# A change to a kernel

A Trainium2 kernel in raw Bass. Each change is traced through the code before it is run; then its result is given, and at the end why.

## The inputs

The reference program's inputs, by name, type and shape:

~~~text
x: float32 [6250, 128]
src: int32 [206250]
dst: int32 [206250]
edge_type_9: int32 [206250]
L0_gnn_W: float32 [128, 128]
L0_gnn_b: float32 [128]
L1_gnn_W_msg: float32 [128, 128]
L1_gnn_b_msg: float32 [128]
L1_gnn_edge_embed: float32 [9, 128]
L1_gnn_W_ih: float32 [384, 128]
L1_gnn_W_hh: float32 [384, 128]
L1_gnn_b_ih: float32 [384]
L1_gnn_b_hh: float32 [384]
~~~

## The kernel

This version passes the check below. Parts that the changes do not touch are left out, as marked.

~~~python
import numpy as np
# ... lines 2 to 8 stand in the diff
N, D, E, TYPES = 6250, 128, 206250, 9
LO = 125
BLOCKS = N // LO
EPS = 1e-5
P = slice(0, LO)
CB = 2
CH = CB * LO
CHUNKS = N // CH
WIN = 2
CHWIN = LO
EDGES_MAX = 128
EDGE = 3 * EDGES_MAX
TA, TB = 3, 3
SLOTS = BLOCKS + TB
WCOLS = WIN * SLOTS
BATCH = 25
BATCHES = CHWIN // BATCH
BANKW = 4
UNIT = 2 * BANKW
UNITS = (CHWIN + UNIT - 1) // UNIT
HOTS = 3
AHEAD = 3
# ... lines 31 to 43 stand in the diff
TBATCH = 10
ON_ACT = 2
# ... lines 46 to 54 stand in the diff
load0_0 load0_1 load0_2 load0_3 load1_0 load1_1 load1_2 load1_3
mismatch flag_sum flag_set v_chain
# ... lines 57 to 62 left out
class Chain:
    def __init__(self, eng, sem):
        self.eng, self.sem, self.base, self.k = eng, sem, 0, 0
    def did(self, ins):
        ins.then_inc(self.sem, 1)
        self.k += 1
        return ins
    def wait(self, but=0):
        self.eng.wait_ge(self.sem, self.base + self.k - but)
    def wait_to(self, k):
        self.eng.wait_ge(self.sem, self.base + k)
    @contextmanager
    def loop(self, i, times, steps):
        before = self.base + self.k
        self.base, self.k = before + steps * i, 0
        yield
        assert self.k == steps, (self.k, steps)
        self.base, self.k = before + steps * times, 0
def over_tiles(eng, body, chain=None, steps=0):
# ... lines 82 to 88 left out
def positive(eng, sem, value):
    if not isinstance(value, int) or value > 0:
        eng.wait_ge(sem, value)
def spread(a, shape):
    return a.unsqueeze(2).broadcast_to(shape)
def gnn(nc, x, edges, dst, dst_heads, w0t, b0, wmt, bm, emb, wiht, whht, bih, bhh, out):
    ctx = ExitStack()
    sems = {name: ctx.enter_context(nc.semaphore(name)) for name in SEMAPHORES}
    def sem(name):
        return sems[name]
    def sb(name, shape, dt):
        return ctx.enter_context(nc.sbuf_tensor(name, shape, dt))
    def dram(name, shape, dt):
        return nc.dram_tensor(name, shape, dt).ap()
    with ctx:
# ... lines 104 to 108 left out
        x_sb = sb("x_sb", [128, BLOCKS, D], F32)
# ... lines 110 to 112 left out
        TW = BLOCKS * 2 * D
        tabs = [sb(f"tab{k}", [128, TW], F16) for k in range(2)]
# ... lines 115 to 127 left out
        mch_s = sb("mch_s", [128, 2, 1 + WIN, CHWIN, TB], F16)
        iota_w = sb("iota_w", [128, WCOLS], F16)
        iota_lo = sb("iota_lo", [128, 128], F16)
        iota_t = sb("iota_t", [128, 1 + WIN, TB], F16)
        ident = sb("ident", [128, 128], F32)
        identh = sb("identh", [128, 128], F16)
# ... lines 134 to 143 stand in the diff
        row_i = sb("row_i", [128, CHUNKS], I32)
        run0 = sb("run0", [128, CHUNKS + 1], F32)
        run1 = sb("run1", [128, CHUNKS], F32)
        run_i = sb("run_i", [128, CHUNKS], I32)
# ... lines 148 to 157 left out
        c0 = sb("c0", [128, BLOCKS], F32)
        epst = sb("epst", [128, 1], F32)
        w0_sb = sb("w0_sb", [128, D], F32)
        b0_sb = sb("b0_sb", [128, D], F32)
        wm_sb = sb("wm_sb", [128, D], F32)
        bm_sb = sb("bm_sb", [128, D], F32)
        wih_sb = sb("wih_sb", [128, 3 * D], F32)
        whh_sb = sb("whh_sb", [128, 3 * D], F32)
        bg_i = sb("bg_i", [128, 3], F32)
        bg_h = sb("bg_h", [128, 3], F32)
        bg = sb("bg", [128, 2], F32)
        gsc = sb("gsc", [128, D], F32)
        ginv = sb("ginv", [128, 1], F32)
        embs = sb("embs", [TYPES, D], F32)
        embh = sb("embh", [TYPES, 2, D], F16)
        pst = sb("pst", [128, CB, 6], F32)
        pmv = sb("pmv", [128, CB, 2], F32)
        prs = sb("prs", [128, CB], F32)
        pnm = sb("pnm", [128, CB], F32)
        h1s = sb("h1s", [128, CB, D], F32)
# ... lines 178 to 185 stand in the diff
        def carve(words, at, *shape):
            n = int(np.prod(shape))
            a = words[:, at:at + n]
# ... lines 189 to 207 stand in the diff
        msgs, at = carve(words, at, CH)
        nin, at = carve(words, at, CH)
        nn, at = carve(words, at, CH)
        hnew, at = carve(words, at, CH)
        h1c, at = carve(words, at, 2, CH)
        counted_n = work[:, 0:BLOCKS * CH // 2].bitcast(F16)
        counted_v = counted_n.rearrange("p (h n) -> p h n", n=CH)
        ps = ctx.enter_context(nc.psum_tensor("ps", [128, 8, 512], F32))
        psD = [ps[:, 4 + k, 0:CH] for k in range(2)]
        psX = ps[P, 6, 0:CB * D].rearrange("p (b f) -> p b f", f=D)
        psT = ps[:, 6, 0:CH]
        psM2 = ps[P, 6, 256:256 + CB * D]
        psM = psM2.rearrange("p (b f) -> p b f", f=D)
        psRZ = ps[:, 0, :].rearrange("p (a n) -> p a n", a=2)[:, :, 0:CH]
        psN = ps[:, 1, :].rearrange("p (a n) -> p a n", a=2)[:, :, 0:CH]
# ... lines 223 to 229 stand in the diff
        out_v = out.rearrange("(p b) f -> p b f", p=LO)
        table_v = table_d.rearrange("(p b) f -> p b f", p=LO)
        XP = 5
        XB = BLOCKS // XP
        flat_e = ring32[:, 0:3 * PARTE]
# ... lines 235 to 240 left out
        rows_in, erows_in, diag, same, lower, sums, before = (cut(k, 128) for k in range(7))
# ... lines 242 to 248 left out
        Gx1s, at = carve(work, 2048, CB, D)
        Gh1s, at = carve(work, at, CB, D)
        Gtbs, at = carve(work, at, CB, D)
        Grz, at = carve(work, at, 2, CH)
        Gaggr, at = carve(work, at, CH)
        Ghst, at = carve(work, at, CH)
        Gmsgs, at = carve(work, at, CH)
        Gnin, at = carve(work, at, CH)
        Gnn, at = carve(work, at, CH)
        Ghnew, at = carve(work, at, CH)
        Gpm2, at = carve(work, at, CB)
        Gzero, at = carve(work, at, 128)
# ... lines 261 to 275 left out
        def by_node(a):
            return a.rearrange("p (w d) -> p d w", d=CB)
        def chunk(m):
            return (CHUNKS - 2, CHUNKS - 1)[m] if m < 2 else m - 2
        def slot(m):
# ... lines 281 to 302 stand in the diff
                  .then_inc(sem("emb_in"), 16)
        def sync_build(sp):
# ... lines 305 to 326 left out
        def sync_result(sp, m):
            sp.wait_ge(sem("result"), m + 1)
# ... lines 329 to 334 stand in the diff
            sp.wait_ge(sem("adj_out1"), 48 * 11)
            for m in range(2, CHUNKS):
                q, s = chunk(m), slot(m)
                for j, (a, b) in enumerate(PARTS):
                    sp.wait_ge(sem("used1"), 4 * (m - 2) + j + 1)
                    sp.wait_ge(sem("added"), 4 * (m - 2) + j + 1)
                    sp.dma_start(ring[:, s, a * CH:b * CH], adj_d[q, :, a * CH:b * CH]).then_inc(sem(f"load{s}_{j}"), 16)
# ... lines 342 to 344 left out
            for m in range(CHUNKS - 4, CHUNKS):
                sync_result(sp, m)
# ... lines 347 to 372 stand in the diff
                      .then_inc(sem(f"cand_in{m}"), 16)
            def run_edges(g):
                gp.wait_ge(sem("run_i"), step_of(g) + 1)
                positive(gp, sem("fields"), g - RAW + 1)
                gp.indirect_dma_start(raw[P, g % RAW, :], None, edges.rearrange("(a n) k -> a (n k)", a=1),
                                      bass.IndirectOffsetOnAxis(run_i[P, g:g + 1], 1)).then_inc(sem(f"runs_in{g % RAW}"), 16)
# ... lines 379 to 400 stand in the diff
            v.wait_ge(sem(f"cand_in{m}"), 16 * n)
            ch.did(v.tensor_tensor(below[P, 0:n, 0:HLEN], cand[P, at, 0:HLEN], spread(thr[P, at], [LO, n, HLEN]),
                                   ALU.is_lt))
            ch.wait()
            ch.did(v.tensor_reduce(cnt[P, at], below[P, 0:n, 0:HLEN], AX, ALU.add))
            ch.wait()
            ch.did(v.tensor_tensor(run0[P, at], row[P, at], cnt[P, at], ALU.add))
            ch.wait()
            v.tensor_scalar(run_i[P, at], run0[P, at], 3.0, None, ALU.mult).then_inc(sem("run_i"), 1)
        def search_odd(v, ch, m):
            a, b = STEPS[m]
            at, n = slice(a, b), b - a
            ch.did(v.tensor_tensor(below[P, 0:n, :], cand[P, at, :], spread(thr1[P, at], [LO, n, CAND]), ALU.is_lt))
            ch.wait()
            ch.did(v.tensor_reduce(cnt1[P, at], below[P, 0:n, :], AX, ALU.add))
            ch.wait()
        def unpack_steps(v, ch, g, n):
            at, to = slice(g % RAW, g % RAW + n), slice(g % FRING, g % FRING + n)
# ... lines 419 to 448 left out
            v.scalar_tensor_tensor(f_small, t_d, float(TB), t_t, ALU.mult, ALU.add).then_inc(sem("fields"), n)
            yield
        def unpack(v, ch, g, n):
            for _ in unpack_steps(v, ch, g, n):
# ... lines 453 to 493 stand in the diff
                                   apply_absolute_value=True))
            v.wait_ge(sem("sq_sum"), 1)
            ch.did(v.scalar_tensor_tensor(sq[:, :], bm_sb[:, :], -1.0, bm_sb[:, :], ALU.mult, ALU.max))
            ch.wait()
            ch.did(v.tensor_tensor(gtmp[:, :], gtmp[:, :], sq[:, :], ALU.add))
            v.wait_ge(sem("wm_norm"), 1)
            ch.wait()
            ch.did(v.scalar_tensor_tensor(gsc[:, :], gsc[:, :], 11.4, gtmp[:, :], ALU.mult, ALU.add))
            ch.wait()
            ch.did(v.tensor_scalar(gsc[:, :], gsc[:, :], 1e-20, 1.0 / 32768, ALU.add, ALU.mult))
            ch.wait()
            ch.did(v.reciprocal(gsc[:, :], gsc[:, :]))
            ch.wait()
            ch.did(v.tensor_tensor(wm_sb[:, :], wm_sb[:, :], gsc[:, :], ALU.mult))
            ch.did(v.tensor_tensor(bm_sb[:, :], bm_sb[:, :], gsc[:, :], ALU.mult))
            ch.did(v.tensor_tensor(embs[:, :], embs[:, :], gsc[0:TYPES, :], ALU.mult))
            ch.did(v.tensor_tensor(bg[:, :], bg_i[:, 0:2], bg_h[:, 0:2], ALU.add))
            ch.wait()
            ch.did(v.tensor_tensor(embf[:, :], embs[:, :], bm_sb[0:TYPES, :], ALU.add))
            ch.wait()
            ch.did(v.tensor_copy(embh[:, 0, :], embf[:, :]))
            ch.wait()
            v.tensor_tensor(embh[:, 1, :], embf[:, :], embh[:, 0, :], ALU.subtract).then_inc(sem("scaled"), 1)
        def check_sorted(v, ch):
            v.wait_ge(sem("dst_in"), 16)
            ch.did(v.tensor_tensor(unsorted[P, :], raw_dst[P, 1:PARTE + 1], raw_dst[P, 0:PARTE], ALU.is_lt))
            ch.wait()
            ch.did(v.tensor_reduce(flags[P, 1:2], unsorted[P, :], AX, ALU.max))
        def scale_rows(v, ch):
            v.wait_ge(sem("ends_in"), 16)
            ch.did(v.tensor_tensor(run1[P, :], row[P, :], cnt1[P, :], ALU.add))
            ch.wait()
            nodes = deg[P, :].rearrange("p (g d) -> p d g", d=WIN)
            ch.did(v.tensor_tensor(nodes[:, 0, :], run1[P, :], run0[P, 0:CHUNKS], ALU.subtract))
            ch.did(v.tensor_tensor(nodes[:, 1, :], run0[P, 1:CHUNKS + 1], run1[P, :], ALU.subtract))
            ch.did(v.tensor_reduce(flags[P, 3:4], cnt1[P, :], AX, ALU.max))
            ch.wait()
            ch.did(v.tensor_scalar(degm[P, :], deg[P, :], 1.0, None, ALU.max))
            v.wait_ge(sem("var0"), BLOCKS)
            ch.did(v.tensor_scalar(a0[P, :], xvar[P, :], 1.0 / D, EPS, ALU.mult, ALU.add))
            ch.wait()
            v.tensor_tensor(a0[P, :], a0[P, :], degm[P, :], ALU.mult).then_inc(sem("a_square"), 1)
            v.wait_ge(sem("g_col"), 1)
            ch.did(v.reciprocal(ginv[:, :], psG))
            v.wait_ge(sem("a_root"), 1)
            ch.did(v.reciprocal(a0[P, :], a0[P, :]))
            ch.wait()
            ch.did(v.tensor_scalar(a0[P, :], a0[P, :], HSCALE, None, ALU.mult))
            ch.wait()
            v.tensor_tensor(c0[P, :], nmean[P, :], a0[P, :], ALU.mult).then_inc(sem("scale0"), 1)
        rows_done = {}
        def rows_vector(v, ch, t):
            for b in range(TBATCH * t, TBATCH * (t + 1)):
                last = v.tensor_scalar(h0[P, b, :], x_sb[P, b, :], a0[P, b:b + 1], c0[P, b:b + 1], ALU.mult, ALU.add)
            ch.did(last)
            rows_done[t] = ch.k
        def split_rows(v, ch, t):
            at = slice(TBATCH * t, TBATCH * t + TBATCH)
            if t < ON_ACT:
                v.wait_ge(sem("h0"), t + 1)
            else:
                ch.wait_to(rows_done[t])
            v.tensor_scalar(tabv[0][P, at, 0, :], h0[P, at, :], 0.0, None, ALU.max).then_inc(sem("tab0"), 1)
# ... lines 557 to 570 stand in the diff
                v.wait_ge(sem("mch"), c + 1)
            before, k = divmod(BATCHES * c + b - HOTS, BATCHES)
# ... lines 573 to 591 left out
            ch.wait(but=WIN)
            v.tensor_tensor(typehot[:, s, :, :, :],
                            iota_t[:, :, :].unsqueeze(1).broadcast_to([128, BATCH, 1 + WIN, TB]),
                            mch_s[:, par, :, at, :].rearrange("p m k t -> p k m t"),
                            ALU.is_equal).then_inc(sem("onehot"), 1)
        def post0_x_vector(v, ch, k):
            v.wait_ge(sem("psX"), k + 1)
            v.tensor_tensor(x_sb[P, blocks(k), :], psX, x_sb[P, blocks(k), :], ALU.add).then_inc(sem("x1"), 1)
# ... lines 600 to 603 left out
            for j in range(CB):
                last = v.bn_aggr(pmv[P, j, :], pst[P, j, :])
            last.then_inc(sem("pvar"), 1)
        def post0_norm_vector(v, ch, k):
            v.wait_ge(sem("pstd"), k + 1)
# ... lines 609 to 626 stand in the diff
                        if b == 3:
                            rows_vector(v, ch, 3)
                    if c >= 2 and b == 1:
# ... lines 630 to 649 stand in the diff
            a, b = (CH * k for k in PARTS[j])
            part, into = ring[P, slot(m), a:b], counted_n[P, a:b]
            if m >= 2:
                v.wait_ge(sem(f"load{slot(m)}_{j}"), 16 * (m // 2))
# ... lines 654 to 675 left out
        def post1_out_vector(v, m):
            q = chunk(m)
            v.wait_ge(sem("psO"), m + 1)
            v.tensor_tensor(x_sb[P, blocks(q), :], psO, x_sb[P, blocks(q), :], ALU.add).then_inc(sem("result"), 1)
        def vector_layer1(v, ch):
            last = CHUNKS - 1
            v.wait_ge(sem("built"), UNITS * CHUNKS)
            for m in range(CHUNKS):
                if m == 0:
                    add_counts(v, m, 0)
                    post0_x_vector(v, ch, last)
# ... lines 687 to 692 stand in the diff
                    add_counts(v, m, 1)
                post1_gate_vector(v, ch, m - 1)
# ... lines 695 to 717 left out
            v.tensor_scalar(flag_i[:, :], psFlag, 0.0, None, ALU.is_gt).then_inc(sem("flag_set"), 1)
# ... lines 719 to 730 left out
        def evacuate(act, c, u):
# ... lines 732 to 735 left out
            to = lambda k, banks, m: adj[c % 2][:, :, k:k + banks * m].rearrange("p h (b x) -> p h b x", b=banks)
# ... lines 737 to 747 left out
        def square(act, b):
            positive(act, sem("var0"), b - JUNK + 1)
            act.activation(junk[P, b % JUNK, :], x_sb[P, b, :], ACT.Square, bias=nmean[P, b:b + 1],
                           accum_out=xvar[P, b:b + 1]).then_inc(sem("var0"), 1)
        def scaled_row(act, b):
            last = act.activation(h0[P, b, :], x_sb[P, b, :], ACT.Relu, bias=c0[P, b:b + 1], scale=a0[P, b:b + 1])
            if b % TBATCH == TBATCH - 1:
                last.then_inc(sem("h0"), 1)
        def post0_aggr_scalar(act, k):
            act.wait_ge(sem("used0"), k + 1)
            positive(act, sem("psX"), k)
            act.activation(by_block(aggr[:, :]), by_node(psD[k % 2]), ACT.Relu, scale=1.0 / HSCALE)\
               .then_inc(sem("aggr"), 1)
        def post0_std_scalar(act, k):
            act.wait_ge(sem("pvar"), k + 1)
            act.activation(prs[P, :], pmv[P, :, 1], ACT.Sqrt, bias=epst[P, :]).then_inc(sem("pstd"), 1)
# ... lines 764 to 775 left out
        def post0_high_scalar(act, k):
            act.wait_ge(sem("psM"), k + 1)
            if k == 0:
                act.wait_ge(sem("tab0"), 2 * (BLOCKS // TBATCH))
# ... lines 780 to 790 left out
        def row_sums(act, k):
            act.wait_ge(sem(f"x_in{k}"), 32)
            for b in range(k * XB, (k + 1) * XB):
                positive(act, sem("sums0"), b - JUNK + 1)
# ... lines 795 to 807 stand in the diff
                    act.activation(a0[P, :], a0[P, :], ACT.Sqrt).then_inc(sem("a_root"), 1)
                    act.wait_ge(sem("scale0"), 1)
                    for b in range(ON_ACT * TBATCH):
                        scaled_row(act, b)
                if c >= 2:
# ... lines 813 to 833 stand in the diff
                        if u == 7:
                            post0_h1_scalar(act, c - 2)
# ... lines 836 to 847 left out
        def post1_gate_scalar(act, m):
# ... lines 849 to 854 left out
            act.activation(nn, nin, ACT.Tanh, bias=bg_i[:, 2:3]).then_inc(sem("nn"), 1)
        def scalar_layer1(act):
            post0_scalar(act, CHUNKS - 1)
            for m in range(CHUNKS):
                post1_message_scalar(act, m)
# ... lines 860 to 883 stand in the diff
            for k, f in enumerate((F_LO, F_COL, F_TA, F_SMALL)):
                last = pe.matmul(psTurn[:, k, :], fields[P, g % FRING, f, :], identh[P, P], start=True, stop=True)
            last.then_inc(sem("turned"), 1)
        def build_window(pe, c, w):
            b, k = divmod(w, BATCH)
# ... lines 889 to 900 left out
        def product0(pe, c, first, last):
            for i in range(first, last):
# ... lines 903 to 905 left out
                if i == 2 * BLOCKS - 1:
                    mm.then_inc(sem("used0"), 1)
# ... lines 908 to 916 stand in the diff
                last = pe.transpose(psT[:, LO * j:LO * (j + 1)], h1s[P, j, :], ident[P, P])
            last.then_inc(sem("psT"), 1)
        def post0_table_tensor(pe, k):
            pe.wait_ge(sem("hst"), k + 1)
            for j in range(CB):
                last = pe.matmul(psM[:, j, :], hst[:, LO * j:LO * (j + 1)], wm_sb[:, :], start=j == 0, stop=False,
                                 skip_group_check=True)
            last.then_inc(sem("psM"), 1)
        def post0_low_tensor(pe, k):
            pe.wait_ge(sem("tab_hi"), k + 1)
            pe.matmul(psM, nidenth[P, P], tabv[1][P, blocks(k), 0, :], start=False, stop=True,
                      skip_group_check=True).then_inc(sem("psF"), 1)
        POST0 = {14: post0_x_tensor, 72: post0_turn_tensor, 88: post0_table_tensor, 104: post0_low_tensor}
        SENT = [0, 14, 38, 60, 80, 100]
        def tensor_build(pe):
            for c in range(CHUNKS):
# ... lines 933 to 940 stand in the diff
                        t = w // BATCH - 1
                        if t == 0:
                            pe.wait_ge(sem("evac"), UNITS)
                        pe.wait_ge(sem("tab0"), 2 * t + 2)
                        product0(pe, 0, 2 * TBATCH * t, 2 * TBATCH * (t + 1))
                    if c >= 2 and w >= 12:
                        if w == 12:
                            pe.wait_ge(sem("evac"), UNITS * c)
                            positive(pe, sem("aggr"), c - 2)
                        b, k = divmod(w, BATCH)
                        to = (SENT[1] * (k - 11) // (BATCH - 12) if b == 0 else
                              SENT[b] + (SENT[b + 1] - SENT[b]) * (k + 1) // BATCH)
                        product0(pe, c - 1, sent, to)
# ... lines 954 to 962 stand in the diff
            pe.wait_ge(sem("evac"), UNITS * CHUNKS)
            pe.wait_ge(sem("aggr"), CHUNKS - 2)
            steps = (post0_x_tensor, post0_turn_tensor, post0_table_tensor, post0_low_tensor)
            for a, b, post in zip((0, 16, 50, 60, 70), (16, 50, 60, 70, 100), steps + (None,)):
# ... lines 967 to 969 left out
        def post1_gates_tensor(pe, m):
# ... lines 971 to 982 left out
            pe.matmul(psN[:, 1, :], whh_sb[:, w], h, start=True, stop=True).then_inc(sem("psN"), 1)
# ... lines 984 to 990 left out
        def tensor_layer1(pe):
            pe.wait_ge(sem("emb_in"), 16 * TA)
            pe.wait_ge(sem("types_moved"), 32)
            pe.wait_ge(sem("tab_lo"), CHUNKS - 1)
            for m in range(CHUNKS):
# ... lines 996 to 998 left out
                else:
                    pe.wait_ge(sem("aggr"), CHUNKS - 1)
                for j, (a, b) in enumerate(PARTS):
                    if m >= 2:
                        pe.wait_ge(sem(f"load{slot(m)}_{j}"), 16 * (m // 2))
# ... lines 1004 to 1020 left out
            pe.matmul(psFlag, over[P, 0:1], ones[P, 0:1], start=True, stop=True).then_inc(sem("flag_sum"), 1)
            post1_turn_tensor(pe, CHUNKS - 1)
        def general_sync(sp):
# ... lines 1024 to 1027 left out
            for k in range(2):
                rows = sum_d[k].rearrange("(p r) f -> p (r f)", p=LO)
# ... lines 1030 to 1085 left out
        def general_gpsimd(gp):
# ... lines 1087 to 1090 left out
            gp.affine_select(out=before[:, :], in_=before[:, :], compare_op=ALU.is_gt, fill=0.0, base=0,
                             pattern=[[-1, 128]], channel_multiplier=1)
            gp.iota(trash_c, [[1, 1]], base=N, channel_multiplier=1,
                    allow_small_or_imprecise_dtypes=True).then_inc(sem("Gconst"), 1)
# ... lines 1095 to 1226 left out
        def general_tensor(pe):
            pe.wait_ge(sem("Gtab_zero"), 1)
            zero = Gzero.bitcast(F16)
            pe.matmul(GpsHist, zero[P, 0:LO], zero[P, 0:BLOCKS], start=True, stop=False,
                      skip_group_check=True).then_inc(sem("Ghist"), 1)
            with pe.Fori(0, PARTE) as t:
                pe.wait_ge(sem("Ghot"), t + 1)
                pe.matmul(GpsHist, ghot[P, 0:LO], ghot[P, 128:128 + BLOCKS], start=False, stop=False,
                          skip_group_check=True).then_inc(sem("Ghist"), 1)
            pe.matmul(GpsHist, zero[P, 0:LO], zero[P, 0:BLOCKS], start=False, stop=True,
                      skip_group_check=True).then_inc(sem("Ghist"), 1)
# ... lines 1238 to 1277 left out
        def general_post1_tensor(pe, n):
# ... lines 1279 to 1289 left out
            pe.matmul(GpsN[:, 1, :], whh_sb[:, w], h, start=True, stop=True).then_inc(sem("GpsN"), 1)
# ... lines 1291 to 1296 left out
        def branch(eng, general):
            eng.wait_ge(sem("flag_set"), 1)
            flag = eng.value_load(flag_i[0:1, 0:1], min_val=0, max_val=1)
            eng.wait_ge(sem("out"), 16 * CHUNKS)
# ... lines 1301 to 1303 left out
        def _(sp):
# ... lines 1305 to 1309 left out
        def _(act):
# ... lines 1311 to 1314 left out
        def _(gp):
            gpsimd_main(gp)
            branch(gp, general_gpsimd)
# ... lines 1318 to 1325 stand in the diff
        def _(pe):
            tensor_prepare(pe)
# ... lines 1328 to 1351 left out
~~~

## The check

Each version is built for the chip and then run in the instruction-level simulator with its race detector on. The run must end, and the outputs must be finite and agree with the reference within bounds. A version can fail by a data race, a semaphore race, a deadlock, NaN or inf, wrong values, a read of memory that it has not written, or a refusal by the build. The simulator fills memory that was never written with NaN and refuses most reads of bytes that still belong to an earlier tile.

## Change 1, to the kernel above

~~~diff
--- before.py
+++ after.py
@@ -2,7 +2,7 @@
 from contextlib import ExitStack, contextmanager
 import concourse.bass as bass
 from concourse import mybir
-F32, F16, I32, I16 = mybir.dt.float32, mybir.dt.float16, mybir.dt.int32, mybir.dt.int16
+F32, F16, BF16, I32 = mybir.dt.float32, mybir.dt.float16, mybir.dt.bfloat16, mybir.dt.int32
 ALU = mybir.AluOpType
 ACT = mybir.ActivationFunctionType
 AX = mybir.AxisListType.X
@@ -31,13 +31,14 @@
 RAW = 6
 FRING = 6
 PARTE = E // LO
-HEADS, HLEN = 1250, 165
+HEADS, HLEN = 3125, 66
 HPART = HEADS // LO
 CAND = HLEN + 64
 PAD = 128
 NOWHERE = 8191
-STEPS = [(0, 2), (2, 5), (5, 10), (10, 15), (15, 20), (20, 25)]
-MAXSTEP = 5
+STEPS = [(0, 1), (1, 3), (3, 8), (8, 14), (14, 20), (20, 25)]
+MAXSTEP = 6
+FIRSTHEADS = 13
 MAGIC = 12582912.0
 HSCALE = 4096.0
 PARTS = [(0, 13), (13, 26), (26, 38), (38, BLOCKS)]
@@ -46,9 +47,9 @@
 JUNK = 6
 SEMAPHORES = """
 heads_in weights_in emb_rows_in dst_in x_in0 x_in1 x_in2 x_in3 x_in4 ends_set ends_in
-thresholds consts consts0 compared counted rows_i cand_in0 cand_in1 cand_in2 cand_in3 cand_in4 cand_in5 run_i
+iotas consts consts0 headhots hist totals counted rows_i bias_parts later_in cand_in0 cand_in1 cand_in2 cand_in3 cand_in4 cand_in5 run_i
 runs_in0 runs_in1 runs_in2 runs_in3 runs_in4 runs_in5
-squares sq_sum wm_norm scaled g_col emb_in sums0 mean0 var0 a_square a_root scale0 h0 tab0 x_b
+squares sq_sum wm_norm scaled g_col emb_in sums0 mean0 var0 a_square a_root scale0 h0 tab0
 fields turned mch onehot built spent evac adj_out0 adj_out1 types_moved
 used0 aggr psX x1 pvar pstd pnm h1 psT hst psM tab_hi psF tab_lo h1T_out
 used1 added h1c_in0 h1c_in1 msg psRZ psN rz nin nn hnew psO result out
@@ -134,10 +135,17 @@
         nidenth = sb("nidenth", [128, 128], F16)
         ones = sb("ones", [128, 128], F32)
         onesh = sb("onesh", [128, 1], F16)
+        iota_s = sb("iota_s", [128, CHUNKS + 1], F16)
+        tri = sb("tri", [128, 128], F32)
+        onesb = sb("onesb", [128, LO], BF16)
+        b_parts = sb("b_parts", [128, CB, D], BF16)
         thr = sb("thr", [128, CHUNKS], F32)
         thr1 = sb("thr1", [128, CHUNKS], F32)
         heads_i = sb("heads_i", [LO, HPART], I32)
-        heads = sb("heads", [LO, HPART], F32)
+        head_q = sb("head_q", [LO, HPART], F32)
+        head_row = sb("head_row", [LO, HPART, 2], F16)
+        head_node = sb("head_node", [LO, HPART, 2], F16)
+        totals = sb("totals", [128, CHUNKS], F32)
         cnt = sb("cnt", [128, CHUNKS], F32)
         cnt1 = sb("cnt1", [128, CHUNKS], F32)
         row = sb("row", [128, CHUNKS], F32)
@@ -178,8 +186,8 @@
         aggr = sb("aggr", [128, CH], F32)
         hst = sb("hst", [128, CH], F32)
         junk = sb("junk", [128, JUNK, D], F16)
-        SW = MAXSTEP * CHWIN
-        compared = tabs[1][:, 0:2 * HPART * SW].rearrange("p (s j n) -> p s j n", s=2, j=HPART)
+        headhot = tabs[1][:, 0:HPART * (LO + 1)].rearrange("p (j n) -> p j n", j=HPART)
+        below_head = tabs[1][:, HPART * (LO + 1):HPART * (LO + CHUNKS + 2)].rearrange("p (j n) -> p j n", j=HPART)
         second = ring32[:, SLOTS * CH // 2:SLOTS * CH]
         cand = second[:, 0:CHUNKS * CAND].rearrange("p (g n) -> p g n", g=CHUNKS)
         early = tabs[0][:, :].bitcast(F32)
@@ -189,19 +197,18 @@
             if len(shape) > 1:
                 a = a.rearrange("p (a b) -> p a b", a=shape[0])
             return a, at + n
-        raw_dst, at = carve(early.bitcast(I32), 0, PARTE + 1)
-        unsorted = early[:, at:at + PARTE // 2].bitcast(F16)
-        at += PARTE // 2
-        below = early[:, at:at + (MAXSTEP * CAND + 1) // 2].bitcast(F16)[:, 0:MAXSTEP * CAND]\
+        below = early[:, 0:(MAXSTEP * CAND + 1) // 2].bitcast(F16)[:, 0:MAXSTEP * CAND]\
             .rearrange("p (g n) -> p g n", g=MAXSTEP)
-        at += (MAXSTEP * CAND + 1) // 2
-        thr16 = early[:, at:at + (CHUNKS * CHWIN + 1) // 2].bitcast(I16)[:, 0:CHUNKS * CHWIN]
-        at += (CHUNKS * CHWIN + 1) // 2
+        at = (MAXSTEP * CAND + 1) // 2
         emb_sb, at = carve(early, at, TYPES, D)
         sq, at = carve(early, at, D)
         gtmp, at = carve(early, at, D)
         embf, at = carve(early, at, D)
         embf = embf[0:TYPES, :]
+        bias_high, at = carve(early, at, D)
+        bias_rest, at = carve(early, at, D)
+        raw_dst, at = carve(early.bitcast(I32), 0, PARTE + 1)
+        unsorted = early[:, at:at + PARTE // 2].bitcast(F16)
         h0 = tabs[1][:, :].bitcast(F32).rearrange("p (b f) -> p b f", f=D)
         words = raw[:, :, :].rearrange("p g n -> p (g n)").bitcast(F32)
         rz, at = carve(words, 0, 2, CH)
@@ -223,7 +230,7 @@
         psO = ps[P, 2, 0:CB * D].rearrange("p (b f) -> p b f", f=D)
         psB = ps[:, 6, 0:128]
         psG = ps[:, 5, 0:1]
-        psCnt = [ps[P, 4 + m % 2, 8 * m:8 * m + b - a] for m, (a, b) in enumerate(STEPS)]
+        psCnt = ps[P, 4, 0:CHUNKS + 1]
         psTurn = ps[:, 7, 0:4 * CHWIN].rearrange("p (k w) -> p k w", k=4)
         psFlag = ps[0:1, 7, 508:509]
         x_v = x.rearrange("(p b) f -> p b f", p=LO)
@@ -281,22 +288,28 @@
             return (m + 1) % 2
         def step_of(g):
             return next(m for m, (a, b) in enumerate(STEPS) if a <= g < b)
+        def load_x(eng, k):
+            for rows in (slice(0, 112), slice(112, LO)):
+                eng.dma_start(x_sb[rows, k * XB:(k + 1) * XB, :], x_v[rows, k * XB:(k + 1) * XB, :])\
+                   .then_inc(sem(f"x_in{k}"), 16)
         def sync_prepare(sp):
             sp.dma_start(heads_i[:, :], dst_heads).then_inc(sem("heads_in"), 16)
-            sp.wait_ge(sem("cand_in0"), 16 * (STEPS[0][1] - STEPS[0][0]))
-            for to, a in ((w0_sb, w0t), (wm_sb, wmt), (wih_sb, wiht), (whh_sb, whht), (bg_i, bih), (bg_h, bhh),
-                          (embs, emb)):
-                sp.dma_start(to[:, :], a).then_inc(sem("weights_in"), 16)
-            for to, a in ((b0_sb[:, :], b0), (bm_sb[:, :], bm)):
-                sp.dma_start(to, a.partition_broadcast(128)).then_inc(sem("weights_in"), 16)
+            for to, a in ((wm_sb[:, :], wmt), (bm_sb[:, :], bm.partition_broadcast(128)), (embs[:, :], emb),
+                          (b0_sb[:, :], b0.partition_broadcast(128)), (bg_i[:, :], bih), (bg_h[:, :], bhh)):
+                sp.dma_start(to, a).then_inc(sem("weights_in"), 16)
             sp.dma_start(emb_sb.rearrange("p t f -> p (t f)"), emb.rearrange("t f -> (t f)").partition_broadcast(128))\
               .then_inc(sem("emb_rows_in"), 16)
-            halo = bass.AP(tensor=dst.tensor, offset=dst.offset, ap=[[PARTE, LO], [1, PARTE + 1]])
-            sp.dma_start(raw_dst[P, :], halo).then_inc(sem("dst_in"), 16)
+            sp.wait_ge(sem("cand_in0"), 16)
+            load_x(sp, 1)
             sp.wait_ge(sem("ends_set"), 1)
             sp.wait_ge(sem("run_i"), 1)
             sp.dma_start(run0[0:LO - 1, CHUNKS:CHUNKS + 1], run0[1:LO, 0:1], allow_slow_non_contiguous=True)\
               .then_inc(sem("ends_in"), 16)
+            sp.wait_ge(sem("runs_in0"), 16)
+            for k in range(2, XP):
+                load_x(sp, k)
+            for to, a in ((w0_sb, w0t), (wih_sb, wiht), (whh_sb, whht)):
+                sp.dma_start(to[:, :], a).then_inc(sem("later_in"), 16)
             sp.wait_ge(sem("scaled"), 1)
             for k in range(TA):
                 sp.dma_start(tabv[1][LO + k:LO + k + 1, 0:TB, :, :], embh[TB * k:TB * (k + 1), :, :])\
@@ -329,6 +342,9 @@
             q = chunk(m)
             sp.dma_start(out_v[:, blocks(q), :], x_sb[P, blocks(q), :]).then_inc(sem("out"), 16)
         def sync_layer1(sp):
+            sp.wait_ge(sem("used0"), CHUNKS)
+            halo = bass.AP(tensor=dst.tensor, offset=dst.offset, ap=[[PARTE, LO], [1, PARTE + 1]])
+            sp.dma_start(raw_dst[P, :], halo).then_inc(sem("dst_in"), 16)
             sync_h1(sp, 0)
             sync_h1(sp, 1)
             sp.wait_ge(sem("adj_out0"), 48 * 12)
@@ -347,26 +363,31 @@
             sp.wait_ge(sem("emb_in"), 16 * TA)
             sp.wait_ge(sem("out"), 16 * CHUNKS)
         def gpsimd_main(gp):
-            gp.iota(thr16, [[WIN, CHUNKS], [BLOCKS, CHWIN]], base=0, channel_multiplier=0).then_inc(sem("thresholds"), 1)
-            gp.memset(onesh[:, :], 1.0)
-            gp.memset(run0[:, CHUNKS:CHUNKS + 1], float(E)).then_inc(sem("ends_set"), 1)
+            gp.iota(iota_lo[:, :], [[1, 128]], base=0, channel_multiplier=0, allow_small_or_imprecise_dtypes=True)
+            gp.iota(iota_s[:, :], [[WIN, CHUNKS + 1]], base=0, channel_multiplier=0, allow_small_or_imprecise_dtypes=True)\
+              .then_inc(sem("iotas"), 1)
             gp.memset(ones[:, :], 1.0)
+            gp.memset(tri[:, :], 1.0)
             gp.memset(ident[:, :], 0.0).then_inc(sem("consts0"), 1)
             gp.iota(thr[:, :], [[WIN, CHUNKS]], base=0, channel_multiplier=BLOCKS, allow_small_or_imprecise_dtypes=True)
             gp.iota(thr1[:, :], [[WIN, CHUNKS]], base=1, channel_multiplier=BLOCKS, allow_small_or_imprecise_dtypes=True)
-            gp.iota(iota_w[:, :], [[1, WCOLS]], base=0, channel_multiplier=0, allow_small_or_imprecise_dtypes=True)
-            gp.iota(iota_lo[:, :], [[1, 128]], base=0, channel_multiplier=0, allow_small_or_imprecise_dtypes=True)
-            gp.iota(iota_t[:, 0, :], [[1, TA]], base=0, channel_multiplier=0, allow_small_or_imprecise_dtypes=True)
-            gp.iota(iota_t[:, 1:1 + WIN, :], [[TB, WIN], [1, TB]], base=0, channel_multiplier=0,
-                    allow_small_or_imprecise_dtypes=True)
+            gp.memset(run0[:, CHUNKS:CHUNKS + 1], float(E)).then_inc(sem("ends_set"), 1)
             gp.wait_ge(sem("consts0"), 1)
+            gp.affine_select(out=tri[:, :], in_=tri[:, :], compare_op=ALU.is_gt, fill=0.0, base=0,
+                             pattern=[[1, 128]], channel_multiplier=-1)
             gp.affine_select(out=ident[:, :], in_=ident[:, :], compare_op=ALU.not_equal, fill=1.0, base=0,
                              pattern=[[-1, 128]], channel_multiplier=1).then_inc(sem("consts0"), 1)
             gp.wait_ge(sem("consts0"), 2)
             gp.tensor_scalar(nidenth[:, :], ident[:, :], -1.0, None, ALU.mult)
-            gp.tensor_copy(identh[:, :], ident[:, :]).then_inc(sem("consts"), 1)
+            gp.tensor_copy(identh[:, :], ident[:, :])
+            gp.memset(onesb[:, :], 1.0)
+            gp.memset(b_parts[:, :, :], 0.0)
+            gp.iota(iota_w[:, :], [[1, WCOLS]], base=0, channel_multiplier=0, allow_small_or_imprecise_dtypes=True)
+            gp.iota(iota_t[:, 0, :], [[1, TA]], base=0, channel_multiplier=0, allow_small_or_imprecise_dtypes=True)
+            gp.iota(iota_t[:, 1:1 + WIN, :], [[TB, WIN], [1, TB]], base=0, channel_multiplier=0,
+                    allow_small_or_imprecise_dtypes=True).then_inc(sem("consts"), 1)
             def candidates(m):
-                gp.wait_ge(sem("rows_i"), m + 1)
+                gp.wait_ge(sem("rows_i"), 1)
                 for g in range(*STEPS[m]):
                     gp.indirect_dma_start(cand[P, g, :], None, dst.rearrange("(a n) -> a n", a=1),
                                           bass.IndirectOffsetOnAxis(row_i[P, g:g + 1], 1))\
@@ -379,22 +400,42 @@
             candidates(0)
             candidates(1)
             run_edges(0)
+            candidates(2)
             run_edges(1)
-            candidates(2)
-            for g in (2, 3, 4):
-                run_edges(g)
+            run_edges(2)
             for m in (3, 4, 5):
                 candidates(m)
-            for g in range(5, CHUNKS):
+            for g in range(3, CHUNKS):
                 run_edges(g)
-        def search_scalars(v, ch, m):
-            at = slice(*STEPS[m])
-            v.wait_ge(sem("counted"), m + 1)
-            ch.did(v.tensor_scalar(row[P, at], psCnt[m], -1.0, 0.0, ALU.add, ALU.max))
-            ch.wait()
-            ch.did(v.tensor_scalar(row[P, at], row[P, at], float(HLEN), None, ALU.mult))
-            ch.wait()
-            v.tensor_copy(row_i[P, at], row[P, at]).then_inc(sem("rows_i"), 1)
+        def search_heads(v, ch):
+            v.wait_ge(sem("heads_in"), 16)
+            ch.did(v.tensor_scalar(head_q[:, :], heads_i[:, :], 1.0 / BLOCKS, 0.5 / BLOCKS - 0.5, ALU.mult, ALU.add))
+            ch.wait()
+            ch.did(v.tensor_scalar(head_row[:, :, :], spread(head_q[:, :], [LO, HPART, 2]), MAGIC, MAGIC, ALU.add,
+                                   ALU.subtract))
+            ch.wait()
+            ch.did(v.scalar_tensor_tensor(head_node[:, :, :], head_row[:, :, :], -float(BLOCKS),
+                                          spread(heads_i[:, :], [LO, HPART, 2]), ALU.mult, ALU.add))
+            ch.wait()
+            v.wait_ge(sem("iotas"), 1)
+            v.tensor_tensor(below_head[P, :, :].rearrange("p j (n t) -> p j n t", t=2),
+                            iota_s[P, :].rearrange("p (n t) -> p n t", t=2).unsqueeze(1)
+                                .broadcast_to([LO, HPART, (CHUNKS + 1) // 2, 2]),
+                            head_node[:, :, :].unsqueeze(2).broadcast_to([LO, HPART, (CHUNKS + 1) // 2, 2]), ALU.is_gt)
+            for a, b in ((0, FIRSTHEADS), (FIRSTHEADS, HPART)):
+                shape = [LO, b - a, (LO + 1) // 2, 2]
+                v.tensor_tensor(headhot[P, a:b, :].rearrange("p j (n t) -> p j n t", t=2),
+                                iota_lo[P, 0:LO + 1].rearrange("p (n t) -> p n t", t=2).unsqueeze(1).broadcast_to(shape),
+                                head_row[:, a:b, :].unsqueeze(2).broadcast_to(shape), ALU.is_equal)\
+                 .then_inc(sem("headhots"), 1)
+            v.wait_ge(sem("hist"), 1)
+            v.tensor_copy(totals[P, :], psCnt[:, CHUNKS:CHUNKS + 1].broadcast_to([LO, CHUNKS])).then_inc(sem("totals"), 1)
+            v.wait_ge(sem("counted"), 1)
+            ch.did(v.tensor_scalar(row[P, :], psCnt[:, 0:CHUNKS], -1.0, 0.0, ALU.add, ALU.max))
+            ch.wait()
+            ch.did(v.tensor_scalar(row[P, :], row[P, :], float(HLEN), None, ALU.mult))
+            ch.wait()
+            v.tensor_copy(row_i[P, :], row[P, :]).then_inc(sem("rows_i"), 1)
         def search_runs(v, ch, m):
             a, b = STEPS[m]
             at, n = slice(a, b), b - a
@@ -453,41 +494,30 @@
                 pass
         def vector_prepare(v, ch):
             v.memset(epst[:, :], EPS)
-            v.wait_ge(sem("heads_in"), 16)
-            ch.did(v.tensor_copy(heads[:, :], heads_i[:, :]))
-            v.wait_ge(sem("thresholds"), 1)
-            ch.wait()
-            def compare(m):
-                a, b = STEPS[m]
-                positive(v, sem("counted"), m - 1)
-                for j in range(HPART):
-                    last = v.tensor_scalar(compared[P, m % 2, j, 0:CHWIN * (b - a)], thr16[P, CHWIN * a:CHWIN * b],
-                                           heads[P, j:j + 1], None, ALU.is_gt)
-                last.then_inc(sem("compared"), 1)
-            compare(0)
-            compare(1)
-            search_scalars(v, ch, 0)
-            compare(2)
-            search_scalars(v, ch, 1)
+            search_heads(v, ch)
+            v.wait_ge(sem("weights_in"), 96)
+            v.tensor_tensor(sq[:, :], wm_sb[:, :], wm_sb[:, :], ALU.mult).then_inc(sem("squares"), 1)
             v.wait_ge(sem("consts"), 1)
+            split_bias(v, ch)
             search_runs(v, ch, 0)
-            compare(3)
+            scale_weights(v, ch)
             unpack(v, ch, 0, 1)
             search_runs(v, ch, 1)
-            search_scalars(v, ch, 2)
-            return compare
-        def search_on(v, ch, compare):
-            compare(4)
-            search_scalars(v, ch, 3)
-            search_runs(v, ch, 2)
-            unpack(v, ch, 1, 2)
-            compare(5)
-            v.wait_ge(sem("weights_in"), 144)
-            v.tensor_tensor(sq[:, :], wm_sb[:, :], wm_sb[:, :], ALU.mult).then_inc(sem("squares"), 1)
-            search_scalars(v, ch, 4)
-            search_runs(v, ch, 3)
-            search_scalars(v, ch, 5)
-            search_runs(v, ch, 4)
+        def split_bias(v, ch):
+            ch.did(v.tensor_copy(b_parts[0:1, 0, :], b0_sb[0:1, :]))
+            ch.did(v.tensor_copy(bias_high.bitcast(BF16)[:, 0:D], b0_sb[:, :]))
+            ch.wait()
+            ch.did(v.tensor_copy(b_parts[0:1, 1, :], b_parts[0:1, 0, :]))
+            ch.did(v.tensor_tensor(bias_rest, b0_sb[:, :], bias_high.bitcast(BF16)[:, 0:D], ALU.subtract))
+            ch.wait()
+            ch.did(v.tensor_copy(bias_high.bitcast(BF16)[:, D:2 * D], bias_rest))
+            ch.wait()
+            ch.did(v.tensor_tensor(bias_rest, bias_rest, bias_high.bitcast(BF16)[:, D:2 * D], ALU.subtract))
+            ch.did(v.tensor_copy(b_parts[32:33, :, :], bias_high.bitcast(BF16)[32:33, D:2 * D].unsqueeze(1)
+                                 .broadcast_to([1, CB, D])))
+            ch.wait()
+            v.tensor_copy(b_parts[64:65, :, :], bias_rest[64:65, :].unsqueeze(1).broadcast_to([1, CB, D]))\
+             .then_inc(sem("bias_parts"), 1)
         def scale_weights(v, ch):
             v.wait_ge(sem("emb_rows_in"), 16)
             ch.did(v.tensor_reduce(gtmp[:, :], emb_sb.rearrange("p t f -> p f t"), AX, ALU.max,
@@ -557,14 +587,6 @@
             v.wait_ge(sem("tab0"), 2 * t + 1)
             v.scalar_tensor_tensor(tabv[0][P, at, 1, :], h0[P, at, :], 0.0, tabv[0][P, at, 0, :], ALU.max,
                                    ALU.subtract).then_inc(sem("tab0"), 1)
-        def add_bias(v, ch, t):
-            at = slice(TBATCH * t, TBATCH * t + TBATCH)
-            if t < ON_ACT:
-                v.wait_ge(sem("h0"), t + 1)
-            else:
-                ch.wait_to(rows_done[t])
-            ch.did(v.tensor_tensor(x_sb[P, at, :], x_sb[P, at, :],
-                                   b0_sb[P, :].unsqueeze(1).broadcast_to([LO, TBATCH, D]), ALU.add))
         def onehots(v, ch, c, b):
             par, s = c % 2, (BATCHES * c + b) % HOTS
             if b == 0:
@@ -609,18 +631,32 @@
             ch.did(v.reciprocal(prs[P, :], prs[P, :]))
             ch.wait()
             v.scalar_tensor_tensor(pnm[P, :], pmv[P, :, 0], -1.0, prs[P, :], ALU.mult, ALU.mult).then_inc(sem("pnm"), 1)
-        def vector_build(v, ch, compare):
+        def vector_build(v, ch):
             for c in range(CHUNKS):
                 steps = iter(())
                 if c % AHEAD == 1 and c + 2 < CHUNKS:
                     steps = unpack_steps(v, ch, c + 2, min(AHEAD, CHUNKS - c - 2))
                 for b in range(BATCHES):
                     onehots(v, ch, c, b)
-                    next(steps, None)
-                    if c == 0 and b == 2:
-                        search_on(v, ch, compare)
+                    if c != 1:
+                        next(steps, None)
+                    if c == 0:
+                        if b == 1:
+                            search_runs(v, ch, 2)
+                        if b == 2:
+                            unpack(v, ch, 1, 2)
+                        if b == 3:
+                            search_runs(v, ch, 3)
+                        if b == 4:
+                            for m in range(4):
+                                search_odd(v, ch, m)
+                            search_runs(v, ch, 4)
                     if c == 1:
                         if b == 0:
+                            search_odd(v, ch, 4)
+                            search_runs(v, ch, 5)
+                            search_odd(v, ch, 5)
+                            scale_rows(v, ch)
                             rows_vector(v, ch, 2)
                         if b >= 1:
                             split_rows(v, ch, b - 1)
@@ -630,20 +666,12 @@
                         post0_x_vector(v, ch, c - 2)
                     if c >= 2 and b == 3:
                         post0_norm_vector(v, ch, c - 2)
-                next(steps, None)
-                if c == 0:
-                    check_sorted(v, ch)
-                    search_runs(v, ch, 5)
-                    scale_weights(v, ch)
-                    for m in range(len(STEPS)):
-                        search_odd(v, ch, m)
-                    scale_rows(v, ch)
                 if c == 1:
                     rows_vector(v, ch, 4)
                     split_rows(v, ch, 4)
-                    for t in range(BLOCKS // TBATCH):
-                        add_bias(v, ch, t)
                     ch.wait()
+                for _ in steps:
+                    pass
             post0_x_vector(v, ch, CHUNKS - 2)
             post0_norm_vector(v, ch, CHUNKS - 2)
         def add_counts(v, m, j):
@@ -687,6 +715,7 @@
                     post0_norm_vector(v, ch, last)
                     for j in range(1, 4):
                         add_counts(v, m, j)
+                    check_sorted(v, ch)
                     continue
                 if m < last:
                     add_counts(v, m, 0)
@@ -795,13 +824,12 @@
                 act.activation(junk[P, b % JUNK, :], x_sb[P, b, :], ACT.Copy, accum_out=xsum[P, b:b + 1])\
                    .then_inc(sem("sums0"), 1)
         def scalar_main(act):
-            act.wait_ge(sem("cand_in0"), 16 * (STEPS[0][1] - STEPS[0][0]))
-            for k in range(XP):
-                for rows in (slice(0, 112), slice(112, LO)):
-                    act.dma_start(x_sb[rows, k * XB:(k + 1) * XB, :], x_v[rows, k * XB:(k + 1) * XB, :])\
-                       .then_inc(sem(f"x_in{k}"), 16)
+            load_x(act, 0)
+            row_sums(act, 0)
+            act.wait_ge(sem("sq_sum"), 1)
+            act.activation(gsc[:, :], psB, ACT.Sqrt).then_inc(sem("wm_norm"), 1)
             turn_scalar(act, 0)
-            row_sums(act, 0)
+            row_sums(act, 1)
             for c in range(CHUNKS):
                 if c == 1:
                     act.wait_ge(sem("a_square"), 1)
@@ -813,21 +841,18 @@
                     post0_aggr_scalar(act, c - 2)
                 for u in range(UNITS):
                     evacuate(act, c, u)
-                    if u == (2 if c else 9) and c + 1 < CHUNKS:
+                    if u == (2 if c else 13) and c + 1 < CHUNKS:
                         turn_scalar(act, c + 1)
                     if c == 0:
-                        if 1 <= u <= 4:
-                            row_sums(act, u)
-                        if u == 5:
+                        if 1 <= u <= 3:
+                            row_sums(act, u + 1)
+                        if u == 4:
                             act.wait_ge(sem("sums0"), BLOCKS)
                             act.activation(nmean[P, :], xsum[P, :], ACT.Copy, scale=-1.0 / D).then_inc(sem("mean0"), 1)
                             act.wait_ge(sem("mean0"), 1)
-                        if 6 <= u:
-                            for b in range(5 * (u - 6), 5 * (u - 5)):
+                        if u >= 5:
+                            for b in range(5 * (u - 5), min(5 * (u - 4), BLOCKS)):
                                 square(act, b)
-                        if u == 15:
-                            act.wait_ge(sem("sq_sum"), 1)
-                            act.activation(gsc[:, :], psB, ACT.Sqrt).then_inc(sem("wm_norm"), 1)
                     if c >= 2:
                         if u == 4:
                             post0_std_scalar(act, c - 2)
@@ -860,24 +885,20 @@
                 post1_gate_scalar(act, m)
         def tensor_prepare(pe):
             pe.wait_ge(sem("consts"), 1)
-            for m in range(3):
-                count(pe, m)
-            turn_tensor(pe, 0)
-            count(pe, 3)
-        def count(pe, m):
-            a, b = STEPS[m]
-            pe.wait_ge(sem("compared"), m + 1)
-            for g in range(b - a):
-                for j in range(HPART):
-                    last = pe.matmul(psCnt[m][:, g:g + 1], compared[P, m % 2, j, CHWIN * g:CHWIN * (g + 1)],
-                                     onesh[P, :], start=j == 0, stop=j == HPART - 1)
-            last.then_inc(sem("counted"), 1)
-        def count_on(pe):
-            count(pe, 4)
-            turn_tensor(pe, 1)
-            count(pe, 5)
+            for j in range(HPART):
+                if j in (0, FIRSTHEADS):
+                    pe.wait_ge(sem("headhots"), 1 if j == 0 else 2)
+                last = pe.matmul(psCnt, headhot[P, j, 0:LO], below_head[P, j, :], start=j == 0, stop=False,
+                                 skip_group_check=True)
+            last.then_inc(sem("hist"), 1)
+            pe.wait_ge(sem("totals"), 1)
+            pe.matmul(psCnt[:, 0:CHUNKS], tri[P, P], totals[P, :], start=False, stop=True, skip_group_check=True)\
+              .then_inc(sem("counted"), 1)
             pe.wait_ge(sem("squares"), 1)
             pe.matmul(psB, ones[:, :], sq[:, :], start=True, stop=True).then_inc(sem("sq_sum"), 1)
+            pe.wait_ge(sem("scaled"), 1)
+            pe.matmul(psG, gsc[0:1, :], ones[0:1, 0:1], start=True, stop=True).then_inc(sem("g_col"), 1)
+            turn_tensor(pe, 0)
         def turn_tensor(pe, g):
             pe.wait_ge(sem("fields"), g + 1)
             positive(pe, sem("mch"), g)
@@ -908,9 +929,14 @@
         def post0_x_tensor(pe, k):
             pe.wait_ge(sem("aggr"), k + 1)
             positive(pe, sem("tab_lo"), k)
+            if k == 0:
+                pe.wait_ge(sem("later_in"), 48)
+                pe.wait_ge(sem("bias_parts"), 1)
             for j in range(CB):
-                last = pe.matmul(psX[:, j, :], aggr[:, LO * j:LO * (j + 1)], w0_sb[:, :], start=True, stop=True)
-            last.then_inc(sem("psX"), 1)
+                pe.matmul(psX[:, j, :], aggr[:, LO * j:LO * (j + 1)], w0_sb[:, :], start=j == 0, stop=False,
+                          skip_group_check=True)
+            pe.matmul(psX, onesb[0:65, :], b_parts[0:65, :, :], start=False, stop=True, skip_group_check=True)\
+              .then_inc(sem("psX"), 1)
         def post0_turn_tensor(pe, k):
             pe.wait_ge(sem("h1"), k + 1)
             for j in range(CB):
@@ -933,8 +959,8 @@
                 sent = 0
                 for w in range(CHWIN):
                     build_window(pe, c, w)
-                    if c == 0 and w == 3 * BATCH - 1:
-                        count_on(pe)
+                    if c == 0 and w == 4 * BATCH - 1:
+                        turn_tensor(pe, 1)
                     if c and w == UNIT and c + 1 < CHUNKS:
                         turn_tensor(pe, c + 1)
                     if c == 1 and w % BATCH == BATCH - 1 and w >= 2 * BATCH - 1:
@@ -954,9 +980,6 @@
                         sent = to
                     if c >= 2 and w in POST0:
                         POST0[w](pe, c - 2)
-                if c == 0:
-                    pe.wait_ge(sem("scaled"), 1)
-                    pe.matmul(psG, gsc[0:1, :], ones[0:1, 0:1], start=True, stop=True).then_inc(sem("g_col"), 1)
                 if c == 1:
                     pe.wait_ge(sem("tab0"), 2 * (BLOCKS // TBATCH))
                     product0(pe, 0, 2 * BLOCKS - 2 * TBATCH, 2 * BLOCKS)
@@ -1318,8 +1341,8 @@
         @block.vector
         def _(v):
             ch = Chain(v, sem("v_chain"))
-            compare = vector_prepare(v, ch)
-            vector_build(v, ch, compare)
+            vector_prepare(v, ch)
+            vector_build(v, ch)
             vector_layer1(v, ch)
             branch(v, general_vector)
         @block.tensor
~~~

### Trace

1. Hunks in order.
- Imports: I16 goes, BF16 comes.
- Constants: HEADS 3125, HLEN 66 (so CAND 130), STEPS recut to sizes 1,2,5,6,6,5, MAXSTEP 6, FIRSTHEADS 13.
- Semaphores: `iotas headhots hist totals bias_parts later_in` in; `thresholds compared x_b` out.
- Buffers: iota_s, tri, onesb, b_parts, head_q, head_row, head_node, totals. headhot and below_head lie in tabs[1]. raw_dst and unsorted now share tabs[0] from word 0 with `below`.
- psCnt: one [125, 26] region in bank 4.
- Sync: weights reordered, x split over queues, dst load moved to layer 1.
- Pool: new constants and a new order of candidates and run_edges.
- Vector: search_heads, split_bias; searches, scale_weights and scale_rows move; check_sorted moves to layer 1; add_bias goes.
- ACT: row_sums, squares and wm_norm move. PE: histogram count, bias through psX, psG earlier.

2. Sizes. 3125·66 = 206250 = E; HPART = 25. The last candidate row starts at 206184 and ends at 206314, inside E + 128. cand takes 25·130 = 3250 words of the 6625 in `second`. headhot ends at 25·126 = 3150 and below_head at 25·152 = 3800, 650 = 25·26 wide, inside 12800. `below` takes 390 words; raw_dst 1651 and unsorted 825, inside 6400. Resident growth is below 2 KiB; the full total cannot be formed from the printed lines.

3. Does the histogram equal the former count? head_q = h/50 − 0.49. For h = 50r it is r − 0.49, for h = 50r+49 it is r + 0.49, so MAGIC rounds both to r. head_node is then 0 to 49. below_head marks node < 2g; column 25 compares with 50 and marks all. psCnt[p,g] sums the heads in row p below 2g. tri keeps column > partition, so the second matmul adds the totals of rows before p. That is the number of heads below 50p+2g, as before.

4. Is the psCnt accumulation legal? The first matmul has `start=j == 0` over all 26 columns, the rest accumulate. Vector reads column 25 after `hist`; PE waits `totals` before adding into columns 0:25. The Trainium skill's PSUM page allows a synchronised read in the middle of a group, and bank 4 is never touched by two engines at once here. Closed.

5. Who writes the search operands? iota_lo and iota_s precede `iotas`, waited before below_head. The Pool engine issues both, and each is elementwise per partition, so each core runs them in order. tri is memset, `consts0` ≥ 1 is waited, affine_select follows, and PE waits `consts`. onesb, b_parts, iota_w and iota_t also precede `consts`. below_head has no increment of its own, but `headhots` sits on a later Vector instruction, and the Trainium skill gives the Vector queue as strict FIFO.

6. Bias parts. Six DMAs give 96 on `weights_in`, waited before b0_sb is read. Vector waits `consts` before writing over the Pool memset of b_parts. Rows 0, 32 and 64 receive high, middle and rest, each step behind ch.wait(); starts are quadrant-aligned and each copy's source has the same partition. Rows 1 to 31 and 33 to 63 are zero. `bias_parts` and `later_in` (3·16 = 48) are waited at k == 0, and PE order covers later k.

7. Does j = 1 of psX lose its value or add to stale data? j = 0 has start and clears the written bits of bank 6 over all four quadrants; j = 1 finds its columns' bits clear and overwrites; the [65]×256 bias matmul then adds to both. Three bf16 parts keep about 24 bits of b0. The removed add_bias added the same b0 before psX was added, so the values agree.

8. Is there a start-up cycle? Vector: heads, `hist`, `totals`, `counted`, `rows_i`, `squares`. PE: `consts`, histogram, `squares`, sq_sum, then `scaled`. ACT: row_sums(0) on x it loads itself, then sq_sum and wm_norm, then turn_scalar(0). Pool: candidates(0), (1), run_edges(0) after run_i 1. Vector scales, unpacks 0 (`runs_in0`), then searches step 1. SP waits cand_in0 = 16 (one DMA), run_i 1, runs_in0 16, then loads x 2 to 4. `runs_in0` grows again only at g = 6, which needs `fields` ≥ 1, after the first 16. No cycle.

9. Chunk 0. Vector: search 2 at b=1, unpack 1 and 2 at b=2 (Pool issues run_edges(1) and (2) after run_i 2), search 3 at b=3, search 4 at b=4. PE turns chunk 1 at w=99; ACT at u=13, whose windows end at 111. ACT sums groups 2, 3, 4 at u=1..3, so `sums0` is 50 at u=4. Squares: u=5 does 0..4, u=14 does 45..49, u=15 none. `var0` reaches 50.

10. Chunk 1, the suspicious order: search_odd(4), search_runs(5) and search_odd(5) still read cand after onehots(1,0) is out. Can evacuation of chunk 1 overwrite cand, if adj[1] shares `second`? PE may build the first 16 windows, but ACT waits `a_square` before its chunk-1 evacuations, and Vector raises that inside scale_rows, after search_odd(5). Closed. `below` in tabs[0] is likewise done before split_rows writes it on the same engine. scale_rows needs var0 = 50, g_col (in tensor_prepare) and a_root, all reachable.

11. Tables in chunk 1. At w=49 PE waits tab0 ≥ 2; split_rows(0) runs at b=1 behind onehots(1,1). At w=124 it waits 8; split_rows(3) runs at b=4. rows_vector(3) is at b=3. h0 overwrites headhot only after Vector passed `hist`. Unpack of 3..5 is now drained after b=4; the next reader, turn_tensor(3), is at c=2, w=8, so nothing in chunk 1 waits for it.

12. psG now waits in bank 5 from start-up to c=1. psD[1] is bank 5, but product0 of chunk 1 starts at c=2; chunk 0 uses bank 4, after psCnt is finished. psB in bank 6 is read before any psX. Closed.

13. raw_dst into tabs[0] in layer 1. SP waits `used0` ≥ 25; each chunk raises it at i = 99, so every product over tab 0 is done. Could counted_n be in the same bytes? The definition of `work` is left out; Vector's only gate before add_counts is `built`, the end of the window builds, which fits the one-hot buffers rather than tabs[0], since product0 of the last chunk still reads tabs[0] then. PE reaches 25 without SP's layer-1 loads, so check_sorted's wait on `dst_in` ends. The final reader of `flags` is also left out.

14. Leftovers: onesh loses its memset; its one printed reader, `count`, is gone. Uses of I16, heads or x_b in omitted lines cannot be seen; none is printed.

15. Weighing: no printed line gives a fault. The riskiest new access is the late read of cand in chunk 1, closed by `act.wait_ge(sem("a_square"), 1)`; next is raw_dst over tabs[0], closed by the `used0` wait. The forecast is a pass, with the residue in the unseen `work` and flag lines.

Verdict before the run: it passes the check (chance of passing: 77 in 100).

### Result

The version failed with a data race.

~~~text
RaceCondition: Single-core race (core 0)
READ(c0) without proper synchronization with prior op WRITE(c0) which is DVE instruction #128, but this READ is only synchronized with DVE instructions through #127.
Prior Instruction I-3995 : DVE TensorTensor wait:S[v_chain]>=103 out=[dt.float32@c0_set:[[50, 125], [1, 50]]] in=[dt.float32@nmean_set:[[50, 125], [1, 50]], dt.float32@a0_set:[[50, 125], [1, 50]]] op=AluOpType.mult  update:S[scale0]++1
Current Instruction I-3996 : DVE TensorScalarPtr out=[dt.float32@tab1_set+2560:[[6400, 125], [1, 128]]] in=[dt.float32@x_sb_set+2560:[[6400, 125], [1, 128]], dt.float32@a0_set+20:[[50, 125], [1, 1]], dt.float32@c0_set+20:[[50, 125], [1, 1]]] op0=AluOpType.mult reverse0=False op1=AluOpType.add reverse1=False apply_transpose=False is_tensor_scalar_addr=False is_scalar_tensor_tensor=False is_tensor_tensor_scan=False negate_second_output=False 
~~~

## Trying a fix

The message names two adjacent Vector instructions. I-3995, DVE #128, is the last line of `scale_rows`: it writes `c0` and raises `scale0`, not `v_chain`. I-3996 is the first `v.tensor_scalar` of `rows_vector(v, ch, 2)`, block 20 (`c0_set+20`, `tab1_set+2560`), and knows Vector only through #127. I-3995's own wait, `v_chain` at 103, covers the scaled `a0`, not its own output. Queue order alone does not complete the write before the scalar is read. The kernel before had `onehots` of chunk 1 between them, whose later chain wait likely covered #128; the change put `scale_rows(v, ch)` directly before `rows_vector(v, ch, 2)`. A repair must make Vector wait for `scale0`; at the end of `scale_rows` it covers all later `rows_vector` calls and keeps the new order. The other moved calls show no such unwaited pair in printed lines.

~~~diff
--- before.py
+++ after.py
@@ -572,4 +572,5 @@
             ch.wait()
             v.tensor_tensor(c0[P, :], nmean[P, :], a0[P, :], ALU.mult).then_inc(sem("scale0"), 1)
+            v.wait_ge(sem("scale0"), 1)
         rows_done = {}
         def rows_vector(v, ch, t):
~~~

The new wait sits directly behind the instruction that raises `scale0` to 1, so it always ends and orders the write of `c0` before blocks 20 to 49 read it. ACT's wait on the same count is unchanged, and neither chain counts nor space move. No new risk comes from the line. What remains is a fault hidden behind this early stop, such as one in layer 1 around `raw_dst`, `flags` or the bias sum, where some lines are left out. Chance of passing: 77 in 100.

The patched version passed the check.

The run confirms that Vector's own wait on `scale0` ends the race; the patched version was not run on a chip. The patch cures the fault and gives up no part of the change. "A repair must make Vector wait for `scale0`" is too strong: the kernel before had no such printed wait in Vector and passed. "likely covered #128" is a guess at left-out lines of `onehots`. The run tested the whole check, not each hunk alone.

## Why change 1 failed

The Trainium skill's Vector engine page decides the case: program order, with its DRAIN, does not make a same-engine read-after-write safe. The page measured a [P,1] statistic used as the next instruction's scalar operand as stale in every trial. `c0` is such an operand of the very next instruction, so a chip is likely harmed; this pair was not run on one. Before the change, the chain wait of `onehots(v, ch, 1, 0)` likely protected `c0`; most of its lines are left out.

The trace in hindsight. Step 10 is the one that failed. It reached "scale_rows needs var0 = 50, g_col (in tensor_prepare) and a_root, all reachable" and stopped at whether the waits end. It never compared the last write of `scale_rows` with the first read of its new neighbour. Step 11 mentions `rows_vector` only for its timing in chunk 1.

The trace assumed without checking that Vector order carries `c0` to its reader. In the failing version the one printed waiter on `scale0` was ACT.

Step 15's "no printed line gives a fault" is false.

To carry over. When a change moves a Vector block so that a new instruction follows its last write, check that the reader waits on the semaphore that this write itself increments, or on an increment that is ordered after that write, or that an explicit drain stands between them. A chain wait does not count a write whose increment goes to another semaphore, unless it counts an instruction behind that write.
